# A change to a kernel

A Trainium2 kernel in Tile. Each change is traced through the code before it is run; then its result is given, and at the end why.

## The reference

~~~python
import numpy as np
import jax
import jax.numpy as jnp
def _softmax(x, axis=-1):
    return jax.nn.softmax(x, axis=axis)
def _gelu(x):
    return jax.nn.gelu(x, approximate=True)
def _silu(x):
    return jax.nn.silu(x)
def _sigmoid(x):
    return jax.nn.sigmoid(x)
def _layernorm(x, axis=-1, eps=1e-5):
    m = jnp.mean(x, axis=axis, keepdims=True)
    v = jnp.var(x, axis=axis, keepdims=True)
    return (x - m) / jnp.sqrt(v + eps)
def _scatter_add(tgt, idx, src, axis=0):
    return tgt.at[idx].add(src)
def _segment_sum(src, seg, n):
    return jax.ops.segment_sum(src, seg, n)
kernel_name = 'mk_rec_standalone_d1_rec_730d6a'
def setup_inputs(seed: int = 0):
    np.random.seed(seed)
    _w = jnp.asarray
    def _rec_inputs():
        import jax
        import jax.numpy as jnp
        _rk = jax.random.key(seed)
        r_x = 7.22013e-05 + 1.00017 * jax.random.normal(jax.random.fold_in(_rk, 1), (4096, 32, 64), jnp.float32)
        return r_x
    r_x = _rec_inputs()
    def _L0_rec_setup():
        import jax, jax.numpy as jnp
        import numpy as np
        NUM_FIELDS = 32
        EMBED_DIM = 64
        BATCH = 4096
        key = jax.random.key(seed)
        kx, kw = jax.random.split(key)
        x = jax.random.normal(kx, (BATCH, NUM_FIELDS, EMBED_DIM), dtype=jnp.float32)
        std = float(np.sqrt(2.0 / (EMBED_DIM + EMBED_DIM)))
        W = jax.random.normal(kw, (EMBED_DIM, EMBED_DIM), dtype=jnp.float32) * std
        return {'x': x, 'W': W}
    _L0_rec_all = _L0_rec_setup()
    _L0_rec_in = {k: v for k, v in _L0_rec_all.items() if k in ('W', )}
    del _L0_rec_all
    return {
        "r_x": r_x,
        "L0_rec_W": _L0_rec_in["W"],
    }
def reference(r_x, L0_rec_W):
    import jax
    import jax.numpy as jnp
    def _L0_rec_ref(x, W):
        import jax, jax.numpy as jnp
        import numpy as np
        NUM_FIELDS = 32
        EMBED_DIM = 64
        BATCH = 4096
        vid = jnp.einsum('bfd,de->bfe', x, W)
        F_ = x.shape[1]
        idx_i, idx_j = jnp.triu_indices(F_, k=1)
        return x[:, idx_i, :] * vid[:, idx_j, :]
    y = _L0_rec_ref(r_x, L0_rec_W)
    return y
~~~

## The kernel

This version passes the check below.

~~~python
from contextlib import ExitStack
import concourse.bass as bass
import concourse.tile as tile
from concourse import mybir
from concourse.masks import make_identity
from concourse._compat import with_exitstack
F32 = mybir.dt.float32
ALU = mybir.AluOpType
def field_chunks(nf, most):
    chunks, cur, size = [], [], 0
    for i in range(nf - 1):
        n = nf - 1 - i
        if cur and size + n > most:
            chunks.append((cur, size))
            cur, size = [], 0
        cur.append(i)
        size += n
    chunks.append((cur, size))
    return chunks
@with_exitstack
def pairwise_bilinear_kernel(
    ctx: ExitStack,
    tc: tile.TileContext,
    x: bass.AP,
    w: bass.AP,
    out: bass.AP,
):
    nc = tc.nc
    P = 128
    B, F, D = x.shape
    NT = B // P
    TPB = 4
    GRP = 8
    NGRP = F // (2 * GRP)
    CHUNK = 66
    AHEAD = 2
    const = ctx.enter_context(tc.tile_pool(name="const", bufs=1))
    xpool = ctx.enter_context(tc.tile_pool(name="x", bufs=AHEAD + 1))
    tpool = ctx.enter_context(tc.tile_pool(name="xT", bufs=2))
    vpool = ctx.enter_context(tc.tile_pool(name="vid", bufs=2))
    opool = ctx.enter_context(tc.tile_pool(name="out", bufs=6))
    ps_t = ctx.enter_context(
        tc.tile_pool(name="ps_t", bufs=3, space=bass.MemoryType.PSUM)
    )
    ps_v = ctx.enter_context(
        tc.tile_pool(name="ps_v", bufs=2, space=bass.MemoryType.PSUM)
    )
    def load(t):
        xt = xpool.tile([P, F, D], F32, tag="x", name=f"x_{t}")
        nc.sync.dma_start(out=xt, in_=x[t * P : (t + 1) * P])
        return xt
    loaded = [load(t) for t in range(min(AHEAD, NT))]
    w2 = const.tile([P, D], F32)
    nc.scalar.dma_start(out=w2[0:D, :], in_=w)
    nc.scalar.dma_start(out=w2[D : 2 * D, :], in_=w)
    ident = const.tile([P, P], F32)
    make_identity(nc, ident)
    chunks = field_chunks(F, CHUNK)
    for t in range(NT):
        if t + AHEAD < NT:
            loaded.append(load(t + AHEAD))
        xt = loaded[t]
        xT = tpool.tile([P, F // 2, P], F32, tag="xT", name=f"xT_{t}")
        for g in range(F // 2 // TPB):
            pt = ps_t.tile([P, TPB, P], F32, tag="pt", name=f"pt_{t}_{g}")
            for k in range(TPB):
                f = 2 * (g * TPB + k)
                nc.tensor.transpose(pt[:, k, :], xt[:, f : f + 2, :], ident)
            nc.scalar.copy(xT[:, g * TPB : (g + 1) * TPB, :], pt)
        vid = vpool.tile([P, F // 2, 2, D], F32, tag="vid", name=f"vid_{t}")
        for g in range(NGRP):
            pv = ps_v.tile([P, 2, GRP, D], F32, tag="pv", name=f"pv_{t}_{g}")
            for k in range(GRP):
                pair = g * GRP + k
                for h in range(2):
                    if pair == 0 and h == 0:
                        continue
                    nc.tensor.matmul(
                        pv[:, h, k, :],
                        lhsT=xT[h * D : (h + 1) * D, pair, :],
                        rhs=w2[h * D : (h + 1) * D, :],
                        start=True,
                        stop=True,
                    )
            for h in range(2):
                k0 = 1 if g == 0 and h == 0 else 0
                nc.scalar.copy(
                    vid[:, g * GRP + k0 : (g + 1) * GRP, h, :], pv[:, h, k0:, :]
                )
        vid = vid.rearrange("p g h e -> p (g h) e")
        start = 0
        for c, (fields, size) in enumerate(chunks):
            ot = opool.tile([P, CHUNK, D], F32, tag="o", name=f"o_{t}_{c}")
            at = 0
            for i in fields:
                n = F - 1 - i
                nc.vector.tensor_tensor(
                    ot[:, at : at + n, :],
                    xt[:, i : i + 1, :].to_broadcast([P, n, D]),
                    vid[:, i + 1 :, :],
                    ALU.mult,
                )
                at += n
            nc.sync.dma_start(
                out=out[t * P : (t + 1) * P, start : start + size, :],
                in_=ot[:, :size, :],
            )
            start += size
_INS = ["r_x", "L0_rec_W"]
_OUTS = [((4096, 496, 64), "float32")]
def kernel(**inputs):
    import numpy as _np
    import concourse.bacc as _bacc
    import concourse.tile as _tile
    from concourse import mybir as _mybir
    from concourse.bass_utils import run_bass_kernel_spmd as _run
    nc = _bacc.Bacc("TRN2", target_bir_lowering=False, num_devices=1)
    arrays, args = {}, []
    for name in _INS:
        a = _np.ascontiguousarray(inputs[name])
        arrays[f"in_{name}_dram"] = a
        args.append(nc.dram_tensor(f"in_{name}_dram", a.shape, _mybir.dt.from_np(a.dtype), kind="ExternalInput").ap())
    for i, (shape, dtype) in enumerate(_OUTS):
        dt = _mybir.dt.from_np(_np.dtype(dtype))
        args.append(nc.dram_tensor(f"out_{i}_dram", shape, dt, kind="ExternalOutput").ap())
    with _tile.TileContext(nc) as tc:
        pairwise_bilinear_kernel(tc, *args)
    r = _run(nc, [arrays], core_ids=[0])
    got = tuple(r.results[0][f"out_{i}_dram"] for i in range(len(_OUTS)))
    return got[0]
~~~

## The check

Each version is built for the chip and then run in the instruction-level simulator with its race detector on. The run must end, and the outputs must be finite and agree with the reference within bounds. A version can fail by a data race, a semaphore race, a deadlock, NaN or inf, wrong values, a read of memory that it has not written, or a refusal by the build. The simulator fills memory that was never written with NaN and refuses most reads of bytes that still belong to an earlier tile. Tile gives a tile its slot at its first write; tiles of one tag take their slots in the order in which the code first writes them, while other ready work may be reordered; a deadlock over slots is found when the kernel is built.

## Change 1, to the kernel above

~~~diff
--- before.py
+++ after.py
@@ -6,17 +6,9 @@
 from concourse._compat import with_exitstack
 F32 = mybir.dt.float32
 ALU = mybir.AluOpType
-def field_chunks(nf, most):
-    chunks, cur, size = [], [], 0
-    for i in range(nf - 1):
-        n = nf - 1 - i
-        if cur and size + n > most:
-            chunks.append((cur, size))
-            cur, size = [], 0
-        cur.append(i)
-        size += n
-    chunks.append((cur, size))
-    return chunks
+SLOTS = [(0, 6), (6, 13), (13, 31)]
+FIRST = [(13, 31, [24, 18, 13]), (6, 13, [10, 8, 6]), (0, 6, [4, 2, 0])]
+SECOND = [(0, 6, [2, 4, 6]), (6, 13, [8, 10, 13]), (13, 31, [18, 31])]
 @with_exitstack
 def pairwise_bilinear_kernel(
     ctx: ExitStack,
@@ -28,53 +20,58 @@
     nc = tc.nc
     P = 128
     B, F, D = x.shape
-    NT = B // P
+    NP = F * (F - 1) // 2
+    R = 2
+    G = B // (P * R)
     TPB = 4
-    GRP = 8
-    NGRP = F // (2 * GRP)
-    CHUNK = 66
-    AHEAD = 2
+    GRP = F // 2 // TPB
+    SLOT = 171
+    AHEAD = 3
+    xg = x.rearrange("(g p r) f d -> g p r f d", p=P, r=R)
+    og = out.rearrange("(g p r) n d -> g p r n d", p=P, r=R)
+    off = [i * (F - 1) - i * (i - 1) // 2 for i in range(F)]
     const = ctx.enter_context(tc.tile_pool(name="const", bufs=1))
-    xpool = ctx.enter_context(tc.tile_pool(name="x", bufs=AHEAD + 1))
-    tpool = ctx.enter_context(tc.tile_pool(name="xT", bufs=2))
+    xpool = ctx.enter_context(tc.tile_pool(name="x", bufs=AHEAD))
+    tpool = ctx.enter_context(tc.tile_pool(name="xT", bufs=1))
     vpool = ctx.enter_context(tc.tile_pool(name="vid", bufs=2))
-    opool = ctx.enter_context(tc.tile_pool(name="out", bufs=6))
+    opool = ctx.enter_context(tc.tile_pool(name="out", bufs=3))
     ps_t = ctx.enter_context(
-        tc.tile_pool(name="ps_t", bufs=3, space=bass.MemoryType.PSUM)
+        tc.tile_pool(name="ps_t", bufs=4, space=bass.MemoryType.PSUM)
     )
     ps_v = ctx.enter_context(
-        tc.tile_pool(name="ps_v", bufs=2, space=bass.MemoryType.PSUM)
+        tc.tile_pool(name="ps_v", bufs=4, space=bass.MemoryType.PSUM)
     )
-    def load(t):
-        xt = xpool.tile([P, F, D], F32, tag="x", name=f"x_{t}")
-        nc.sync.dma_start(out=xt, in_=x[t * P : (t + 1) * P])
-        return xt
-    loaded = [load(t) for t in range(min(AHEAD, NT))]
     w2 = const.tile([P, D], F32)
     nc.scalar.dma_start(out=w2[0:D, :], in_=w)
     nc.scalar.dma_start(out=w2[D : 2 * D, :], in_=w)
+    def load(g):
+        xt = xpool.tile([P, R, F, D], F32, tag="x", name=f"x_{g}")
+        if g == 0:
+            h = F // 2
+            nc.sync.dma_start(out=xt[:, 0, h:, :], in_=xg[g][:, 0, h:, :])
+            nc.sync.dma_start(out=xt[:, 0, :h, :], in_=xg[g][:, 0, :h, :])
+            for r in range(1, R):
+                nc.sync.dma_start(out=xt[:, r], in_=xg[g][:, r])
+        else:
+            nc.sync.dma_start(out=xt, in_=xg[g])
+        return xt
+    loaded = [load(g) for g in range(AHEAD)]
     ident = const.tile([P, P], F32)
     make_identity(nc, ident)
-    chunks = field_chunks(F, CHUNK)
-    for t in range(NT):
-        if t + AHEAD < NT:
-            loaded.append(load(t + AHEAD))
-        xt = loaded[t]
-        xT = tpool.tile([P, F // 2, P], F32, tag="xT", name=f"xT_{t}")
-        for g in range(F // 2 // TPB):
-            pt = ps_t.tile([P, TPB, P], F32, tag="pt", name=f"pt_{t}_{g}")
-            for k in range(TPB):
-                f = 2 * (g * TPB + k)
-                nc.tensor.transpose(pt[:, k, :], xt[:, f : f + 2, :], ident)
+    def project(xt, r, tag, order):
+        xT = tpool.tile([P, F // 2, P], F32, tag="xT", name=f"xT_{tag}")
+        vid = vpool.tile([P, F // 2, 2, D], F32, tag="vid", name=f"vid_{tag}")
+        for g in order:
+            pairs = range(g * TPB, (g + 1) * TPB)
+            pt = ps_t.tile([P, TPB, P], F32, tag="pt", name=f"pt_{tag}_{g}")
+            for k, pair in enumerate(pairs):
+                nc.tensor.transpose(
+                    pt[:, k, :], xt[:, r, 2 * pair : 2 * pair + 2, :], ident
+                )
             nc.scalar.copy(xT[:, g * TPB : (g + 1) * TPB, :], pt)
-        vid = vpool.tile([P, F // 2, 2, D], F32, tag="vid", name=f"vid_{t}")
-        for g in range(NGRP):
-            pv = ps_v.tile([P, 2, GRP, D], F32, tag="pv", name=f"pv_{t}_{g}")
-            for k in range(GRP):
-                pair = g * GRP + k
+            pv = ps_v.tile([P, 2, TPB, D], F32, tag="pv", name=f"pv_{tag}_{g}")
+            for k, pair in enumerate(pairs):
                 for h in range(2):
-                    if pair == 0 and h == 0:
-                        continue
                     nc.tensor.matmul(
                         pv[:, h, k, :],
                         lhsT=xT[h * D : (h + 1) * D, pair, :],
@@ -82,30 +79,44 @@
                         start=True,
                         stop=True,
                     )
-            for h in range(2):
-                k0 = 1 if g == 0 and h == 0 else 0
-                nc.scalar.copy(
-                    vid[:, g * GRP + k0 : (g + 1) * GRP, h, :], pv[:, h, k0:, :]
-                )
-        vid = vid.rearrange("p g h e -> p (g h) e")
-        start = 0
-        for c, (fields, size) in enumerate(chunks):
-            ot = opool.tile([P, CHUNK, D], F32, tag="o", name=f"o_{t}_{c}")
-            at = 0
-            for i in fields:
-                n = F - 1 - i
-                nc.vector.tensor_tensor(
-                    ot[:, at : at + n, :],
-                    xt[:, i : i + 1, :].to_broadcast([P, n, D]),
-                    vid[:, i + 1 :, :],
-                    ALU.mult,
-                )
-                at += n
-            nc.sync.dma_start(
-                out=out[t * P : (t + 1) * P, start : start + size, :],
-                in_=ot[:, :size, :],
+            nc.scalar.copy(
+                vid[:, g * TPB : (g + 1) * TPB].rearrange("p k h e -> p h k e"), pv
             )
-            start += size
+        return vid.rearrange("p g h e -> p (g h) e")
+    def products(xt, vid, ot, base, r, fields):
+        for i in fields:
+            n = F - 1 - i
+            nc.vector.tensor_tensor(
+                ot[:, off[i] - base : off[i] - base + n, :],
+                xt[:, r, i : i + 1, :].to_broadcast([P, n, D]),
+                vid[:, i + 1 :, :],
+                ALU.mult,
+            )
+    for g in range(G):
+        xt = loaded[g]
+        for r in range(R):
+            t = g * R + r
+            first = t == 0
+            vid = project(xt, r, t, range(GRP - 1, -1, -1) if first else range(GRP))
+            plan = FIRST if first else SECOND if t == 1 else None
+            for s, (lo, hi) in enumerate(SLOTS):
+                if plan:
+                    lo, hi, ends = plan[s]
+                else:
+                    ends = [hi]
+                ot = opool.tile([P, SLOT, D], F32, tag="o", name=f"o_{t}_{s}")
+                base = off[lo]
+                at = hi if first else lo
+                for e in ends:
+                    a, b = (e, at) if first else (at, e)
+                    products(xt, vid, ot, base, r, range(b - 1, a - 1, -1) if first else range(a, b))
+                    nc.sync.dma_start(
+                        out=og[g][:, r, off[a] : off[b], :],
+                        in_=ot[:, off[a] - base : off[b] - base, :],
+                    )
+                    at = e
+        if g + AHEAD < G:
+            loaded.append(load(g + AHEAD))
 _INS = ["r_x", "L0_rec_W"]
 _OUTS = [((4096, 496, 64), "float32")]
 def kernel(**inputs):
~~~

### Trace

1. The hunks, in order.
- `field_chunks` is replaced by the tables `SLOTS`, `FIRST`, `SECOND` of field ranges.
- Constants: `R = 2`, `G = 16`, `GRP = 4`, `SLOT = 171`, `AHEAD = 3`; views `xg`, `og`; table `off`.
- Pools: `x` 3 bufs of twice the size, `xT` 1, `out` 3, `ps_t` 4, `ps_v` 4.
- `load` moves after the `w2` DMAs; group 0 arrives in three DMAs.
- `project`: the matmuls join the transpose loop; `pv` shrinks from `[P, 2, 8, D]` to `[P, 2, TPB, D]`; the skip of field 0 goes; one `nc.scalar.copy` per `pv` replaces two.
- `products` and the main loop: output by slot, several DMAs per `ot` for t = 0 and 1; the prefetch moves to the end of a group.

2. SBUF per partition. `x`: 2·32·64·4 = 16384 B, ×3 = 49152. `xT`: 16·128·4 = 8192. `vid`: 8192 ×2 = 16384. `out`: 171·256 = 43776, ×3 = 131328. `const`: 256 + 512 = 768. Sum: 49152 + 8192 + 16384 + 131328 + 768 = 205824 B. The Trainium skill, "SBUF — State Buffer", gives about 208 KiB usable. The margin is about 7,000 B, so it fits.

3. PSUM space. `pt` is 4·128·4 = 2048 B, one bank, ×4. `pv` is 2·4·64·4 = 2048 B, one bank, ×4. That is 8 banks of 8: full, but within the limit.

4. Indices. `off[i] = 31i − i(i−1)/2`: off[2] = 61, off[4] = 118, off[6] = 171, off[8] = 220, off[10] = 265, off[13] = 325, off[18] = 405, off[24] = 468, off[31] = 961 − 465 = 496. Slot sizes: 171, 325 − 171 = 154, 496 − 325 = 171. All are at most `SLOT`, so no slice of `ot` overruns.

5. Are all 496 pairs stored? t = 0, slot (13, 31), `at = 31`: ranges (24, 31), (18, 24), (13, 18). The first writes `ot[:, 143:171]` and stores it to pairs 468:496. Slot (6, 13): (10, 13), (8, 10), (6, 8). Slot (0, 6): (4, 6), (2, 4), (0, 2). Fields 0 to 30 each appear once. t = 1: (0, 2), (2, 4), (4, 6); (6, 8), (8, 10), (10, 13); (13, 18), (18, 31). From t = 2 on, `ends = [hi]` gives one store per slot. Each DMA reads `off[a] − base : off[b] − base`, exactly what `products` wrote for fields a to b − 1. The unwritten tail of the 154-pair slot is never read.

6. Row mapping. `xg` and `og` both split rows as `(g p r)`, and both are indexed `[g][:, r]`, so input row g·256 + 2p + r goes to the same output row. The loads for g = 0 cover fields 16:32 and 0:16 of r = 0 and all of r = 1, which is the whole tile.

7. Slots of `x`. Loads 0, 1, 2 take three slots. `load(g + AHEAD)` is traced after both r passes of g, so `load(3)` needs the release of `x_0`, whose readers are already traced and depend on no later load. The last load is at g = 12 (`load(15)`), and `loaded[15]` exists. No cycle forms. `xT` with one buf: `xT_{t+1}` waits on the matmuls of t, which need only `pv` slots freed by earlier copies; `vid_{t+2}` waits on the products of t, which wait on `ot` stores of earlier slots. Every wait points backwards in trace order.

8. Contents of `vid`. The view `vid[:, 4g:4g+4]` rearranged to `p h k e` has shape [128, 2, 4, 64], matching `pv`; dim 0 stays the partition, with three free dims of steps 64, 128, 1. Field 2·pair + h lands at `(g h)` index 2·pair + h. All eight `pv[:, h, k, :]` slices are written before the copy, field 0 included, so the whole-tile read meets no unwritten bytes. ScalarE may read PSUM and write SBUF. For t = 0 the reversed `order` still covers g = 3, 2, 1, 0. Each matmul has `start=True, stop=True` on its own columns, so cleared bits harm no sum.

9. Which bank does each matmul write, and from which row tile? The operands are `lhsT=xT[h * D : (h + 1) * D, pair, :]` and `w2[h * D : (h + 1) * D, :]`: K = 64, starting at partition 0 for h = 0 and at 64 for h = 1. The Trainium skill, "TensorE: Matmul & The Clock Gate", states that the row tile follows the operands' start partition and that matmuls in distinct row groups run concurrently. So h = 0 and h = 1 are different row tiles. In the passing code `pv` was `[P, 2, 8, D]`: h = 0 held bytes 0–2047 and h = 1 bytes 2048–4095, one bank for each row tile. Now `pv[:, h, k, :]` starts at byte 1024h + 256k. For t = 0, g = 3: k = 0, h = 0 writes bytes 0–255; k = 0, h = 1 writes 1024–1279; k = 1, h = 0 writes 256–511; the last, k = 3, h = 1, writes 1792–2047. All lie in one bank, on all 128 partitions, so all four quadrants.

10. Does anything separate these writes? The two matmuls are neighbours on TensorE: `for h in range(2)` is the inner loop, and nothing stands between them. Their columns are disjoint, neither reads what the other writes, and both inputs (`xT` group copy, `w2`) are ready before the first, so no data dependency gives a semaphore. Matmuls start and end in program order, but that order does not keep two row tiles from overlapping in time. Tile gives two TensorE instructions queue order only. The Trainium skill, "PSUM — Partial Sum Buffer", states that different row tiles cannot access one bank at the same time, that software must synchronise them, and that such writes to one bank and quadrant raised error 1004 at four or more fp32 columns; here there are 64. The pair h = 0, h = 1 is a PSUM bank conflict, present in every `pv` tile, first at `pv_0_3`.

11. Remaining places. The transposes into `pt` use all 128 partitions of `xt` and `ident`, one full tile, so they share a bank safely in queue order. The copy out of `pv` reads bytes all eight matmuls wrote and waits on them. Partial stores from `ot` and later `products` touch disjoint ranges, and the DRAM ranges of the stores do not overlap.

12. Weighing. Space fits, with PSUM exactly full; indices, coverage and slot order close. One fault remains: alternating row tiles writing one bank with no wait, on every schedule, from the first group of matmuls. The printed lines do not show whether the builder rejects this pattern at build time or the detector models row tiles. On the printed lines the forecast is failure by a PSUM bank conflict between the h = 0 and h = 1 matmuls into `pv`.

Verdict before the run: it fails with a data race (chance of passing: 17 in 100).

### Result

The version failed with a data race.

~~~text
PsumBankConflict: PSUM bank conflict (core 0): PE WRITE(pv_0_3_100) and the earlier PE WRITE(pv_0_3_100) both use PSUM bank 4, partitions 0-31, and nothing orders them: the earlier instruction is PE instruction #15 and engine PE is only synchronized with PE instructions through #4. PSUM collision: two Tensor Engine matmuls from different row tiles (stationary operands at SBUF partitions 0 and 64, tiling mode 64x128) write the same PSUM bank quadrant (partitions 0-127 and 0-127) without ordering. The PE array runs different row tiles of one tiling mode concurrently; on trn2 this is NRT error 1004 (PSUM_COLLISION) at 4 or more fp32 columns per matmul and silently wrong sums at 1-2 columns.
Prior Instruction I-101 :  PE Matmult wait:S[Activation_49]>=1 out=[dt.float32@pv_0_3_100_set:[[512, 128], [1, 64]]] in=[dt.float32@w2_76_set:[[64, 64], [1, 64]], dt.float32@xT_0_92_set+1536:[[2048, 64], [1, 128]]] start_tensor_calc=True stop_tensor_calc=True tile_size=(64, 128) tile_position=(0, 0) 
Current Instruction I-102 :  PE Matmult wait:S[DMAHW2_49]>=16 out=[dt.float32@pv_0_3_100_set+256:[[512, 128], [1, 64]]] in=[dt.float32@w2_76_set+4096:[[64, 64], [1, 64]], dt.float32@xT_0_92_set+132608:[[2048, 64], [1, 128]]] start_tensor_calc=True stop_tensor_calc=True tile_size=(64, 128) tile_position=(64, 0) 
~~~

## Trying a fix

Steps 9 and 10 found this fault. I-101 (h = 0, row tile 0) and I-102 (h = 1, row tile 64, output at `+256` elements) write bank 4 of `pv_0_3`; I-102 waits only on `DMAHW2_49`. The repair is to give each h its own bank in every `pv`.

~~~diff
--- before.py
+++ after.py
@@ -40,5 +40,5 @@
     )
     ps_v = ctx.enter_context(
-        tc.tile_pool(name="ps_v", bufs=4, space=bass.MemoryType.PSUM)
+        tc.tile_pool(name="ps_v", bufs=2, space=bass.MemoryType.PSUM)
     )
     w2 = const.tile([P, D], F32)
@@ -70,5 +70,5 @@
                 )
             nc.scalar.copy(xT[:, g * TPB : (g + 1) * TPB, :], pt)
-            pv = ps_v.tile([P, 2, TPB, D], F32, tag="pv", name=f"pv_{tag}_{g}")
+            pv = ps_v.tile([P, 2, 2 * TPB, D], F32, tag="pv", name=f"pv_{tag}_{g}")
             for k, pair in enumerate(pairs):
                 for h in range(2):
@@ -81,5 +81,6 @@
                     )
             nc.scalar.copy(
-                vid[:, g * TPB : (g + 1) * TPB].rearrange("p k h e -> p h k e"), pv
+                vid[:, g * TPB : (g + 1) * TPB].rearrange("p k h e -> p h k e"),
+                pv[:, :, :TPB, :],
             )
         return vid.rearrange("p g h e -> p (g h) e")
~~~

The h stride becomes 2048 B, so h = 0 stays in the first bank of a slot and h = 1 in the second, on reuse too. Two slots of two banks plus four for `pt` still make eight. The copy reads only the written `:TPB` part, but now spans two banks in one instruction, a new risk. Fewer `pv` slots only wait on earlier copies. A hidden fault in the new stores remains possible but unlikely. Chance of passing: 88 in 100.

The patched version passed the check.

The run confirms that the build accepts a copy spanning two banks and that no second fault showed; the patched version was not run on a chip. The patch cures the fault: each `h` has its own bank, with no added wait between row tiles. It gives up two of the four `pv` slots and leaves half of each `pv` bank unused. The joined loop and the single copy stay. No other place needs mending.

## Why change 1 failed

The rule comes from the Trainium skill, "PSUM — Partial Sum Buffer": different row tiles may not access one bank at once, and software must order them. With 64 columns per matmul, a chip would likely raise error 1004 as well (not run).

The same matmul lines were safe before the change because `GRP = 8` made each `h` fill exactly one bank; nothing else in them kept the row tiles apart.

The trace in hindsight. Steps 9 and 10 decided it: they named the two row tiles, the shared bank and the first tile that the message reports.

Step 10 is false in "both inputs (`xT` group copy, `w2`) are ready before the first": I-102 carries its own DMA wait, likely for the load of `w2[D : 2 * D, :]`. That wait does not order it after I-101, so the finding stands.

The result settles the doubt of step 12: the build accepts the pattern and the detector models row tiles. The patched version keeps the SBUF pools, tables and loads, and passes, which supports steps 2 and 4 to 7.

To carry over. When a change resizes a PSUM tile, or alters where matmuls of different row tiles write or how they are ordered (here operands starting at partitions 0 and 64), work out each write's byte offset and check that different row tiles of one tiling mode do not write the same 2 KiB bank and quadrant without a wait or an explicit drain between them.
